# A change to a kernel

A Trainium2 kernel in raw Bass. Each change is traced through the code before it is run; then its result is given, and at the end why.

## The kernel

This version passes the check below. Parts that the changes do not touch are left out, as marked.

~~~python
import concourse.bass as bass
from concourse import mybir
from contextlib import ExitStack
F32 = mybir.dt.float32
BF16 = mybir.dt.bfloat16
U32 = mybir.dt.uint32
ALU = mybir.AluOpType
ACT = mybir.ActivationFunctionType
AX = mybir.AxisListType
P = 128
BATCH, SEQ, C = 4, 1024, 128
T = BATCH * SEQ
# ... lines 13 to 19 left out
class Chain:
    def __init__(self, eng, sem, base=0):
        self.eng, self.sem, self.base, self.n = eng, sem, base, 0
    def link(self, ins):
        self.n += 1
        ins.then_inc(self.sem, 1)
        self.eng.wait_ge(self.sem, self.base + self.n)
# ... lines 27 to 37 left out
    def sb(self, name, shape, dt=F32):
        return self.ctx.enter_context(self.nc.sbuf_tensor(f"{self.name}_{name}", shape, dt))
    def ps(self, name, shape=(P, 512), dt=F32):
        return self.ctx.enter_context(self.nc.psum_tensor(f"{self.name}_{name}", list(shape), dt))
    def sem(self, name):
        self.sems.append(self.nc.alloc_semaphore(f"{self.name}_{name}"))
        return self.sems[-1]
class Norm:
    def __init__(self, nc, s, X, XN, XT, ident, banks):
        self.nc, self.X, self.XN, self.XT, self.ident, self.banks = nc, X, XN, XT, ident, banks
# ... lines 48 to 52 left out
    def vector(self, dve):
# ... lines 54 to 61 left out
        v.tensor_tensor(dev[:], stats[:, :, 1], stats[:, :, 4], ALU.subtract).then_inc(self.chain, 1)
# ... lines 63 to 72 left out
        for i in range(NT):
            v.tensor_scalar(self.XN[:, i], self.X[:, i], mean[:, i:i + 1], self.rstd[:, i:i + 1], ALU.subtract, ALU.mult).then_inc(self.xn_ready, 1)
# ... lines 75 to 89 left out
def descending_rank(nc, c, rank, tmp, v, n):
    c.link(nc.vector.memset(rank[:], 0.0))
    for j in range(n):
        other = v[:, :, j:j + 1]
        if j:
            c.link(nc.vector.tensor_tensor(tmp[:, :, :j], other.to_broadcast([P, v.shape[1], j]), v[:, :, :j], ALU.is_gt))
            c.link(nc.vector.tensor_tensor(rank[:, :, :j], rank[:, :, :j], tmp[:, :, :j], ALU.add))
        if j < n - 1:
            m = n - 1 - j
            c.link(nc.vector.tensor_tensor(tmp[:, :, j + 1:], other.to_broadcast([P, v.shape[1], m]), v[:, :, j + 1:], ALU.is_ge))
            c.link(nc.vector.tensor_tensor(rank[:, :, j + 1:], rank[:, :, j + 1:], tmp[:, :, j + 1:], ALU.add))
def mixer_and_top2(nc, X, XN, XT, ident, x_dram, in_proj_w, A_log, B_mat, C_mat, out_proj_w, ln_w, ln_b, gate_w, gate_b, w1, b1, w2, b2):
    DI, DS = B_mat.shape
# ... lines 103 to 118 stand in the diff
    tr_use = {}
    def use_tr(*names):
        for name in names:
            tr_use[name] = len(tr_use)
# ... lines 123 to 132 left out
    wT_dram = nc.dram_tensor("top2_weights", [E, T], F32).ap()
    with Stage(nc, "mix") as s:
        wiT = s.sb("wiT", [P, 2 * CT * P])
        woT = s.sb("woT", [P, CT, C])
# ... lines 137 to 143 stand in the diff
        wi = q[:, 0:2 * CT * C // 2].rearrange("p (k c) a -> p k (c a)", k=2 * CT)
# ... lines 145 to 162 stand in the diff
        b1s = s.sb("b1s", [P, NH])
        w2s = s.sb("w2s", [P, NH, C])
        b2s = s.sb("b2s", [E, C])
        stats = s.sb("stats", [P, TPB, 6])
# ... lines 167 to 178 left out
        oT = s.sb("oT", [P, 2, GROUP])
        pj, po, ph = ([s.ps(f"{n}{k}") for k in range(2)] for n in ("pj", "po", "ph"))
        acc, tr = s.ps("acc"), s.ps("tr")
        w_in, c_in, w_mm, w_copied, exp_ready, pj_mm, pj_used, scanned, y_ready = (s.sem(n) for n in (
# ... lines 183 to 189 stand in the diff
            "logits_mm", "shifted", "ex_ready", "w_ready", "wt_mm", "wt_copied", "up_mm", "relu_done", "h_ready", "down_mm"))
        acc_mm, o_copied, moe_added = (s.sem(n) for n in ("acc_mm", "o_copied", "moe_added"))
        aff_in, istats_done, ivar_ready, istd_ready, ixn_ready, tr_mm, tr_free = (s.sem(n) for n in (
            "aff_in", "istats_done", "ivar_ready", "istd_ready", "ixn_ready", "tr_mm", "tr_free"))
# ... lines 194 to 196 left out
        with nc.Block() as block:
# ... lines 198 to 229 left out
            def _(pe):
# ... lines 231 to 327 left out
                for k in range(CT):
                    last = nc.tensor.transpose(pj[1][:, k * P:(k + 1) * P], wo[:, k * P:(k + 1) * P], ident[:])
                last.then_inc(w_mm, 1)
# ... lines 331 to 466 left out
            def _(pool):
# ... lines 468 to 477 left out
                    xt = X[:, n * TPG:(n + 1) * TPG]
                    nc.gpsimd.tensor_tensor(xt, xt, XN[:, n * TPG:(n + 1) * TPG], ALU.add).then_inc(moe_added, 1)
                def largest(b):
# ... lines 481 to 486 stand in the diff
                    for m in range(GPB * NH):
                        weigh(b * GPB * NH + m)
                        if m == REACH and b + 2 < BATCH:
# ... lines 490 to 494 left out
                add_out(NG - 1)
                pool.wait_ge(moe_added, NG)
            @block.vector
# ... lines 498 to 524 stand in the diff
                    dr, ct = divmod(k, CT)
                    src = xs[:, ct] if dr == 0 else xs[:, ct, ::-1]
                    c.link(nc.vector.tensor_tensor_scan(S[:, k, LEAD:], decay[:].to_broadcast([P, SEQ]), src, 0.0, ALU.mult, ALU.add))
                def reaches(b):
                    dve.sem_inc(scanned, 1)
                    c.link(redu(mx[:], S[:, :, LEAD:].rearrange("p k (c t) -> p k c t", t=CHUNK), AX.X, ALU.max, apply_absolute_value=True))
                    for dr in range(2):
                        last = tt(reach[:, dr * CT:(dr + 1) * CT], absB[:].unsqueeze(2).to_broadcast([P, CT, NCHUNK, DS]),
                                  mx[:, dr * CT:(dr + 1) * CT].unsqueeze(3).to_broadcast([P, CT, NCHUNK, DS]), ALU.mult)
# ... lines 534 to 558 stand in the diff
                        nc.vector.bn_stats(istats[:, t], X[:, b * TPB + t]).then_inc(istats_done, 1)
                    dve.wait_ge(istats_done, (b + 1) * TPB + 1)
                    c.link(tt(imean[:], istats[:, :, 1], istats[:, :, 4], ALU.add))
                    c.link(tt(idev[:], istats[:, :, 1], istats[:, :, 4], ALU.subtract))
# ... lines 563 to 566 left out
                    stt(ivar[:], ivar[:], 1.0 / C, idev[:], ALU.mult, ALU.add).then_inc(ivar_ready, 1)
                def normalise_in(b):
                    dve.wait_ge(istd_ready, b + 1)
                    c.link(nc.vector.reciprocal(irstd[:], idev[:]))
                    for t in range(TPB):
                        i = b * TPB + t
# ... lines 573 to 596 stand in the diff
                        else:
                            ins.then_inc(y_ready, 1)
                            dve.wait_ge(y_ready, b + 1)
                def add_mixed(b):
# ... lines 601 to 609 left out
                    c.link(tt(dev[:], stats[:, :, 1], stats[:, :, 4], ALU.subtract))
# ... lines 611 to 614 left out
                    stt(var[:], var[:], 1.0 / C, dev[:], ALU.mult, ALU.add).then_inc(var_ready, 1)
                def normalise(b):
                    dve.wait_ge(std_ready, b + 1)
                    c.link(nc.vector.reciprocal(rstd[:], dev[:]))
                    for t in range(TPB):
                        i = b * TPB + t
                        ts(XN[:, i], X[:, i], mean[:, t:t + 1], rstd[:, t:t + 1], ALU.subtract, ALU.mult).then_inc(xn_ready, 1)
                def route(b):
                    dve.wait_ge(logits_mm, b + 1)
                    c.link(tt(lg[:], po[0][:, 0:TPB * E].rearrange("p (t e) -> p t e", e=E), gb[:].unsqueeze(1).to_broadcast([P, TPB, E]), ALU.add))
                    c.link(redu(red[:], lg[:], AX.X, ALU.max))
                    tt(lg[:], lg[:], red[:].to_broadcast([P, TPB, E]), ALU.subtract).then_inc(shifted, 1)
                    dve.wait_ge(ex_ready, b + 1)
                    descending_rank(nc, c, rank, tmp, ex, E)
                    c.link(redu(red[:], ex[:], AX.X, ALU.add))
                    c.link(nc.vector.reciprocal(red[:], red[:]))
                    c.link(tt(ex[:], ex[:], red[:].to_broadcast([P, TPB, E]), ALU.mult))
                    stt(lg[:], rank[:], 1.5, ex[:], ALU.is_lt, ALU.mult).then_inc(w_ready, 1)
# ... lines 633 to 636 left out
                dve.wait_ge(c_in, 48)
                dve.wait_ge(exp_ready, 1)
                c.link(ts(al[:], al[:], -BOUND, -0.01, ALU.max, ALU.min))
                c.link(ts(decay[:], al[:, 0, 0:1], -1.0, None, ALU.mult))
# ... lines 641 to 649 stand in the diff
                c.link(ts(absB[:], B[:], -1.0, None, ALU.mult))
# ... lines 651 to 662 stand in the diff
                reaches(0)
                statistics_in(1)
                gains(0)
# ... lines 666 to 689 left out
def relu_attention(nc, X, XN, XT, ident, Wq, Wk, Wv):
# ... lines 691 to 697 left out
    with Stage(nc, "attn") as s:
# ... lines 699 to 702 left out
        mask = s.sb("mask", [P, GROUP])
# ... lines 704 to 721 left out
        with nc.Block() as block:
# ... lines 723 to 727 left out
            def _(pool):
                nc.gpsimd.memset(zeros[:], 0.0).then_inc(mask_made, 1)
                nc.gpsimd.memset(mask[:], 1.0 / SEQ).then_inc(mask_made, 1)
                pool.wait_ge(mask_made, 2)
                nc.gpsimd.affine_select(out=mask[:], in_=mask[:], compare_op=ALU.is_ge, fill=0.0, base=0,
# ... lines 733 to 735 left out
                with pool.Fori(0, BATCH) as b:
                    pool.wait_ge(head_done, b * H + 2)
                    nc.gpsimd.tensor_copy(xb[:], XT[:, bass.ds(b * SEQ, SEQ)]).then_inc(xb_ready, 1)
                    with pool.Fori(0, H // 2) as h2:
                        for par in range(2):
                            hh = b * H + h2 * 2 + par
                            pool.wait_ge(head_done, hh + 1)
                            nc.gpsimd.tensor_copy(wqk_f[:, par:par + 1], wqk[:, bass.ds(h2 * 2 + par, 1)]).then_inc(wqk_ready, 1)
            @block.tensor
            def _(pe):
                pe.wait_ge(w_in, 48)
                for h in range(H):
                    nc.tensor.matmul(sc[h // 4][:, (h % 4) * C:(h % 4 + 1) * C], wq[:, h], wk[:, h], start=True, stop=True)
                    last = nc.tensor.transpose(sc[2 + h // 4][:, (h % 4) * C:(h % 4 + 1) * C], wv[:, h], ident[:])
                last.then_inc(w_mm, 1)
# ... lines 751 to 754 left out
                pe.sem_inc(head_done, 2)
                with pe.Fori(0, BATCH) as b:
# ... lines 757 to 759 left out
                    for half in range(2):
                        nc.tensor.matmul(op[half][:], ident[:], XT[:, bass.ds(b * SEQ + half * GROUP, GROUP)], start=True, stop=False)
                    with pe.Fori(0, H // 2) as h2:
                        for par in range(2):
# ... lines 764 to 766 left out
                            for half in range(2):
                                nc.tensor.matmul(qp[half][:], wqk_f[:, par], XT[:, bass.ds(b * SEQ + half * GROUP, GROUP)],
                                                 start=True, stop=True).then_inc(q_mm, 1)
                            for m in range(KT):
                                ins = nc.tensor.matmul(sc[2 + m // TPG][:, (m % TPG) * C:(m % TPG + 1) * C], xb[:, m * P:(m + 1) * P],
                                                       wvT[:, bass.ds(h, 1), :].rearrange("p a c -> p (a c)"), start=True, stop=True)
# ... lines 773 to 804 left out
            def _(act):
# ... lines 806 to 811 left out
                with act.Fori(0, BATCH) as b:
                    with act.Fori(0, H // 2) as h2:
# ... lines 814 to 827 left out
            def _(dve):
# ... lines 829 to 833 left out
                dve.sem_inc(x_added, 1)
                with dve.Fori(0, BATCH) as b:
                    with dve.Fori(0, H // 2) as h2:
                        for par in range(2):
# ... lines 838 to 843 left out
                            for k, (_, _, _, w, on_diag) in enumerate(BLOCKS):
                                if on_diag:
                                    dve.wait_ge(s_mm, hh * NB + (k + 1))
                                    nc.vector.scalar_tensor_tensor(sim[:, par, k, 0:w], sc[k % SC][:, 0:w], 0.0, mask[:, 0:w],
# ... lines 848 to 850 left out
                    for half in range(2):
                        dve.wait_ge(t_mm, b * 2 + (half + 1))
                        xt = X[:, bass.ds(b * KT + half * TPG, TPG), :]
                        nc.vector.tensor_tensor(xt, sc[half][:].rearrange("p (t c) -> p t c", c=C), xt, ALU.add).then_inc(x_added, 1)
                dve.wait_ge(x_added, 2 * BATCH + 1)
def moe_grouped(nc, X, XN, XT, ident, router_w, bias, up_w, down_w, shared_up, shared_down):
    E, I = router_w.shape[0], up_w.shape[2]
    G, TOPG, K = 8, 4, 8
    EG = E // G
# ... lines 860 to 871 left out
    with Stage(nc, "grp") as s:
# ... lines 873 to 881 left out
        m1, m2, cnt, rank, tmp = (s.sb(n, [P, TPG, G]) for n in ("m1", "m2", "cnt", "rank", "tmp"))
        top = s.sb("top", [P, TPG, K])
        one = s.sb("one", [P, TPG, 1])
# ... lines 885 to 894 left out
        up_mm, relu_done, sq_done, h_done, down_mm, o_copied, tr_mm, x_added, ch = (s.sem(n) for n in (
# ... lines 896 to 899 left out
        with nc.Block() as block:
# ... lines 901 to 1033 left out
            def _(dve):
                c = Chain(dve, ch)
                tt, ts, stt, red = nc.vector.tensor_tensor, nc.vector.tensor_scalar, nc.vector.scalar_tensor_tensor, nc.vector.tensor_reduce
# ... lines 1037 to 1040 left out
                def rank_step(a, b):
                    for q in range(a, b):
                        other = m1[:, :, q:q + 1]
                        if q:
                            c.link(tt(tmp[:, :, :q], other.to_broadcast([P, TPG, q]), m1[:, :, :q], ALU.is_gt))
                            c.link(tt(rank[:, :, :q], rank[:, :, :q], tmp[:, :, :q], ALU.add))
                        if q < G - 1:
                            c.link(tt(tmp[:, :, q + 1:], other.to_broadcast([P, TPG, G - 1 - q]), m1[:, :, q + 1:], ALU.is_ge))
                            c.link(tt(rank[:, :, q + 1:], rank[:, :, q + 1:], tmp[:, :, q + 1:], ALU.add))
                def route_step(g, k):
                    sg_ = sg[:, g * TPG:(g + 1) * TPG]
                    thr = top[:, :, K - 1:K].to_broadcast([P, TPG, E])
                    if k == 0:
                        dve.wait_ge(sg_ready, g + 1)
                        c.link(tt(sfc[:], sg_, bs[:].unsqueeze(1).to_broadcast([P, TPG, E]), ALU.add))
                        c.link(red(flat(m1), grp(sfc), AX.X, ALU.max))
                    elif k == 1:
                        c.link(tt(grp(eq), grp(sfc), bcast(flat(m1), EG), ALU.is_equal))
# ... lines 1059 to 1073 left out
                    elif k == 9:
                        for i in range(TPG):
                            nc.vector.max(top[:, i], v2[:, i]).then_inc(ch, 1)
                        c.n += TPG
                        dve.wait_ge(ch, c.n)
# ... lines 1079 to 1094 left out
                    elif k == 13:
# ... lines 1096 to 1098 left out
                        dve.sem_inc(c_ready, 1)
# ... lines 1100 to 1128 left out
def selective_scan(nc, X, XN, XT, ident, in_proj_w, conv_w, conv_b, x_proj_w, A_log, D, out_proj_w):
    DI, TAPS = conv_w.shape[0], conv_w.shape[2]
    CT = DI // P
    N = A_log.shape[0]
    PAD = TAPS - 1
    L = 64
# ... lines 1135 to 1138 left out
    ROW = 1 + 2 * N
# ... lines 1140 to 1142 left out
    with Stage(nc, "ssm") as s:
# ... lines 1144 to 1156 left out
        after = s.sb("after", [P, P])
        ones = s.sb("ones", [P, P])
        halves = s.sb("halves", [P, TPB, HALF])
        steps = s.sb("steps", [P, 8])
# ... lines 1161 to 1188 left out
        G = s.sb("G", [P, 2, GROUP])
# ... lines 1190 to 1205 left out
        E_ready, EB_ready, bc_mm, G_ready, sum_mm, Mt_ready, y_mm, y_ready, out_mm, x_added, ch, ach = (s.sem(n) for n in (
# ... lines 1207 to 1211 left out
        with nc.Block() as block:
# ... lines 1213 to 1224 left out
            def _(pool):
# ... lines 1226 to 1230 left out
                nc.gpsimd.memset(steps[:], 1.0).then_inc(made, 1)
# ... lines 1232 to 1236 left out
                def keep(t, pattern, base, mult):
                    nc.gpsimd.affine_select(out=t, in_=t, compare_op=ALU.is_ge, fill=0.0, base=base, pattern=pattern, channel_multiplier=mult).then_inc(made, 1)
# ... lines 1239 to 1249 left out
                for part in range(3):
                    pool.wait_ge(made, 19 + 4 * part)
                    for h in range(HALF):
                        base = -(h * 4 * N + part * N)
                        nc.gpsimd.affine_select(out=selC[:, :, h * L:(h + 1) * L], in_=selC[:, :, h * L:(h + 1) * L], compare_op=ALU.not_equal, fill=1.0,
                                                base=base, pattern=[[-1, N], [0, L]], channel_multiplier=1).then_inc(made, 1)
                        nc.gpsimd.affine_select(out=selR[:, h], in_=selR[:, h], compare_op=ALU.not_equal, fill=1.0,
                                                base=base, pattern=[[0, P // N], [-1, N]], channel_multiplier=1).then_inc(made, 1)
# ... lines 1258 to 1265 left out
                def states(b):
                    for n in range(N):
# ... lines 1268 to 1271 left out
                        nc.gpsimd.tensor_tensor(EB[:, n % 2].rearrange("p (i t) -> p i t", t=L), E[:, n % 2].rearrange("p (i t) -> p i t", t=L),
                                                bcast(Bt[:, b % 2, :, n], L), ALU.mult).then_inc(EB_ready, 1)
# ... lines 1274 to 1280 left out
            def _(pe):
# ... lines 1282 to 1284 left out
                for k in range(CT):
                    nc.tensor.transpose(pj[1][:, k * P:(k + 1) * P], wo[:, k * P:(k + 1) * P], ident[:])
                    last = nc.tensor.transpose(sm[:, k * P:k * P + ROW], wx[:, k * P:(k + 1) * P], ident[0:ROW, 0:ROW])
                last.then_inc(w_mm, 1)
# ... lines 1289 to 1293 left out
                def project(b, n):
# ... lines 1295 to 1300 left out
                    at = b * SEQ + half * GROUP
                    nc.tensor.matmul(pj[n % 2][:], wiT[:, k * P:(k + 1) * P], XT[:, at:at + GROUP], start=True, stop=True).then_inc(pj_mm, 1)
                def front(b):
# ... lines 1304 to 1334 left out
                    nc.tensor.matmul(sm[:, TPB * ROW:TPB * ROW + TPB], after[:], delta[:, par], start=True, stop=True).then_inc(suf_mm, 1)
# ... lines 1336 to 1408 left out
                def states(b):
# ... lines 1410 to 1420 left out
                    for n in range(N):
                        pe.wait_ge(G_ready, b * N + n + 1)
                        nc.tensor.matmul(acc[:], ident[:], G[:, n % 2], start=(n == 0), stop=(n == N - 1)).then_inc(sum_mm, 1)
# ... lines 1424 to 1439 left out
            def _(act):
# ... lines 1441 to 1447 left out
                nc.scalar.activation(wxT[:], sm[:, 0:CT * P].rearrange("p (k c) -> p k c", c=P)[:, :, 0:ROW], ACT.Copy).then_inc(w_copied, 1)
# ... lines 1449 to 1529 left out
            def _(dve):
                c = Chain(dve, ch)
                tt, ts, stt = nc.vector.tensor_tensor, nc.vector.tensor_scalar, nc.vector.scalar_tensor_tensor
# ... lines 1533 to 1559 left out
                def front(b):
# ... lines 1561 to 1564 left out
                    stt(delta[:, par], raw[:, :, 0], 0.0, e1[:], ALU.max, ALU.add).then_inc(delta_ready, 1)
# ... lines 1566 to 1570 left out
                    stt(C3[:, par], b1[:], low2[:], q1[:], ALU.mult, ALU.add).then_inc(C_ready, 1)
# ... lines 1572 to 1574 left out
                    tt(wa[:], negA[:].unsqueeze(1).to_broadcast([P, TPB, N]), bcast(sm[:, TPB * ROW:TPB * ROW + TPB], N), ALU.mult).then_inc(wa_done, 1)
                    if b:
                        dve.wait_ge(Pd_ready, b)
                    for g in range(2):
                        dve.wait_ge(inc_mm, 2 * b + g + 1)
                        c0, m = g * CPG, CPG - g
                        total = (tp[0] if g == 0 else sm)[:].rearrange("p (c t) -> p c t", t=L)[:, 0:m, L - 1]
                        tt(pa[:, :, c0 + 1:c0 + 1 + m], bcast(negA[:], m), total.unsqueeze(1).to_broadcast([P, N, m]), ALU.mult).then_inc(pa_done, 1)
# ... lines 1583 to 1600 left out
                def states(b):
                    for n in range(N):
# ... lines 1603 to 1607 left out
                        tt(G[:, n % 2], cb[n % 2][:], EB[:, n % 2], ALU.mult).then_inc(G_ready, 1)
                        beside(b - 1, n)
                def mask(b):
# ... lines 1611 to 1613 left out
                    tt(Mt[:].rearrange("p i (h t) -> p i h t", h=HALF), acc[:].rearrange("p (i t) -> p i t", t=L).unsqueeze(2).to_broadcast([P, TPB, HALF, L]),
                       le[:].rearrange("p (h t) -> p h t", h=HALF).unsqueeze(1).to_broadcast([P, TPB, HALF, L]), ALU.mult).then_inc(Mt_ready, 1)
                def skip(b, k, g):
                    m = b * 4 + k * 2 + g
                    at = slice(g * GROUP, (g + 1) * GROUP)
                    dve.wait_ge(y_mm, m + 1)
                    stt(yt[:, k, at], xc[:, b, k, at], Ds[:, k:k + 1], tp[g][:], ALU.mult, ALU.add).then_inc(yt_half, 1)
# ... lines 1621 to 1651 left out
def capacity_route(nc, X, XN, XT, ident, router_w, idx, capacity, prefetch):
    E = router_w.shape[0]
    with Stage(nc, "route") as s:
# ... lines 1655 to 1660 left out
        before = s.sb("before", [P, P])
# ... lines 1662 to 1668 left out
        ahead_ready, cnt_mm, cnt_ready, cntT_mm, ch = (s.sem(n) for n in (
            "ahead_ready", "cnt_mm", "cnt_ready", "cntT_mm", "vector_chain"))
        norm = Norm(nc, s, X, XN, XT, ident, bank[2:4])
        with nc.Block() as block:
# ... lines 1673 to 1677 left out
            def _(pool):
                nc.gpsimd.memset(before[:], LEAST).then_inc(made, 1)
                nc.gpsimd.iota(number[:], pattern=[[P, NT]], base=(E - 1) * capacity, channel_multiplier=1).then_inc(made, 1)
                for e in range(E):
                    nc.gpsimd.memset(first[:, e:e + 1], float((e - 1) * capacity)).then_inc(made, 1)
# ... lines 1683 to 1734 left out
            def _(dve):
                c = Chain(dve, ch)
                tt, ts, stt, redu = nc.vector.tensor_tensor, nc.vector.tensor_scalar, nc.vector.scalar_tensor_tensor, nc.vector.tensor_reduce
# ... lines 1738 to 1741 left out
                tt(lg[:], lg[:], red[:].to_broadcast([P, NT, E]), ALU.subtract).then_inc(shifted, 1)
# ... lines 1743 to 1751 left out
                for i in range(NT):
# ... lines 1753 to 1759 left out
                    stt(ahead[:, i % 2, a:b], pb[:, a:b], p_i, before[:], ALU.subtract, ALU.is_lt).then_inc(ahead_ready, 1)
# ... lines 1761 to 1778 left out
def moe_capacity(nc, X, XN, XT, ident, idx, ys_dram, load_next, router_w, W1, b1, W2, b2):
    E, F = W1.shape[0], W1.shape[2]
    KT = F // P
    CAP, ROWS = capacity_rows(E)
# ... lines 1783 to 1789 left out
    with Stage(nc, "cap") as s:
# ... lines 1791 to 1810 left out
        with Stage(nc, "experts") as s1:
# ... lines 1812 to 1822 left out
            with nc.Block() as block:
                @block.gpsimd
                def _(pool):
                    pool.wait_ge(cleared, 16 * (E - 1))
                    for i in range(NT):
                        nc.gpsimd.indirect_dma_start(xs_dram, bass.IndirectOffsetOnAxis(ap=idx[:, i:i + 1], axis=0), XN[:, i], None).then_inc(sent, 16)
# ... lines 1829 to 1938 left out
def delta_rule(nc, X, XN, XT, ident, idx, ys_dram, routed_experts, W_qkvb, W_o, ln_g, ln_b, next_gate_w, gates):
    S = BATCH
    D_ = 64
    NH = W_o.shape[1] // D_
    JT = SEQ // P
# ... lines 1944 to 1958 left out
    ROWS = NORM + 2 * S
# ... lines 1960 to 1962 left out
    with Stage(nc, "delta") as s:
# ... lines 1964 to 1971 left out
        with Stage(nc, "wload") as s1:
# ... lines 1973 to 1978 left out
            w_in, w_mm, w_copied, wb_zero, x_added, stats_done, var_ready, std_ready, xn_ready, t_mm, xt_ready, ch = (s1.sem(n) for n in (
# ... lines 1980 to 1992 left out
            with nc.Block() as block:
# ... lines 1994 to 1998 left out
                def _(pool):
                    for i in range(NT):
                        nc.gpsimd.indirect_dma_start(XN[:, i], None, ys_dram, bass.IndirectOffsetOnAxis(ap=idx[:, i:i + 1], axis=0)).then_inc(back_in[i // TPG], 16)
# ... lines 2002 to 2009 left out
                def _(pe):
# ... lines 2011 to 2018 left out
                    for part in range(3):
                        for a in range(NCH):
                            last = nc.tensor.transpose(pw[part * 2 + a // 4][:, (a % 4) * P:(a % 4 + 1) * P], wn[:, part, a], ident[:])
                    last.then_inc(w_mm, 1)
# ... lines 2023 to 2033 left out
                def _(act):
# ... lines 2035 to 2041 left out
                    def weights(part):
                        for half in range(2):
# ... lines 2044 to 2047 left out
                            for sh in range(SHIFTS):
# ... lines 2049 to 2051 left out
                                last = nc.scalar.activation(dst[..., 0:D_ - sh], src[..., sh:], ACT.Copy)
                            last.then_inc(w_copied, 1)
# ... lines 2054 to 2071 left out
                def _(dve):
                    c = Chain(dve, ch)
                    tt, ts, stt = nc.vector.tensor_tensor, nc.vector.tensor_scalar, nc.vector.scalar_tensor_tensor
                    def statistics(g):
# ... lines 2076 to 2082 left out
                        tt(mean[:, own], stats[:, own, 1], stats[:, own, 4], ALU.add).then_inc(ch, 1)
                        tt(dev[:, own], stats[:, own, 1], stats[:, own, 4], ALU.subtract).then_inc(ch, 1)
                        tt(var[:, own], stats[:, own, 2], stats[:, own, 5], ALU.add).then_inc(ch, 1)
                        c.n += 3
                        dve.wait_ge(ch, c.n)
                        ts(mean[:, own], mean[:, own], 0.5, None, ALU.mult).then_inc(ch, 1)
                        stt(dev[:, own], dev[:, own], 0.25, dev[:, own], ALU.mult, ALU.mult).then_inc(ch, 1)
                        c.n += 2
                        dve.wait_ge(ch, c.n)
                        stt(var[:, own], var[:, own], 1.0 / C, dev[:, own], ALU.mult, ALU.add).then_inc(var_ready, 1)
# ... lines 2093 to 2107 left out
        with Stage(nc, "dots") as s1:
# ... lines 2109 to 2148 left out
            with nc.Block() as block:
                @block.gpsimd
                def _(pool):
                    pool.wait_ge(h_out, 16)
                    for I in range(NI):
                        for pos in made_by["pool"]:
# ... lines 2155 to 2158 left out
                            at = 0
# ... lines 2160 to 2246 left out
                def _(dve):
                    tt, stt = nc.vector.tensor_tensor, nc.vector.scalar_tensor_tensor
# ... lines 2249 to 2279 left out
        with Stage(nc, "alg") as s1:
# ... lines 2281 to 2290 left out
            b_mm, b_ready, ch, alpha_ready, alpha_mm = (s1.sem(n) for n in ("b_mm", "b_ready", "vector_chain", "alpha_ready", "alpha_mm"))
            with nc.Block() as block:
# ... lines 2293 to 2296 left out
                def _(pe):
                    for par in range(2):
                        for jj in range(JT // 2):
                            last = nc.tensor.matmul(pb[jj * Q32:(jj + 1) * Q32, :], wb2[:, par], XTj[:, :, 2 * jj + par], start=(par == 0), stop=(par == 1))
                    last.then_inc(b_mm, 1)
                    for (t, r), i in PAIRS.items():
                        pe.wait_ge(alpha_ready, i + 1)
                        last = nc.tensor.transpose(pa[i // 4][:, (i % 4) * P:(i % 4 + 1) * P], alphaT[:, i], ident[:])
# ... lines 2305 to 2384 left out
        with Stage(nc, "out") as s1:
# ... lines 2386 to 2394 left out
            total, away, spread, dev, rstd, shift = (s1.sb(n, [P, JT, S]) for n in ("total", "away", "spread", "dev", "rstd", "shift"))
# ... lines 2396 to 2409 left out
            with nc.Block() as block:
# ... lines 2411 to 2558 left out
                def _(dve):
# ... lines 2560 to 2566 left out
                    ts, stt = nc.vector.tensor_scalar, nc.vector.scalar_tensor_tensor
# ... lines 2568 to 2650 left out
def sinkhorn_gates(nc, ident, v, coef):
# ... lines 2652 to 2655 left out
    ROWS = BATCH * E
    EIGHT = 8
    OB = 4
    with Stage(nc, "sink") as s:
        ones = s.sb("ones", [P, P])
        vp = s.sb("vp", [P, TPB, BATCH, E])
        col = s.sb("col", [P, BATCH, E])
        row = s.sb("row", [P, NT])
        rowm = s.sb("rowm", [P, NT, 1])
        place = s.sb("place", [P, SEQ])
# ... lines 2666 to 2668 left out
        left = s.sb("left", [ROWS, 2, SEQ])
# ... lines 2670 to 2677 left out
        sp_, ct, rk = s.ps("sums"), s.ps("chosenT"), s.ps("rank")
        made, v_ready, sums_mm, vt_mm, left_ready, spot_ready, chosen_mm, hit_ready = (s.sem(n) for n in (
            "made", "v_ready", "sums_mm", "vt_mm", "left_ready", "spot_ready", "chosen_mm", "hit_ready"))
        rank_mm, best_ready, consts, vp_ready, ch = (s.sem(n) for n in ("rank_mm", "best_ready", "consts", "vp_ready", "vector_chain"))
        with nc.Block() as block:
# ... lines 2683 to 2714 left out
            def _(dve):
                c = Chain(dve, ch)
                tt, ts, stt, redu = nc.vector.tensor_tensor, nc.vector.tensor_scalar, nc.vector.scalar_tensor_tensor, nc.vector.tensor_reduce
# ... lines 2718 to 2736 left out
                for k in range(TAKEN // EIGHT):
                    top = best[:, k * EIGHT:(k + 1) * EIGHT]
# ... lines 2739 to 2773 left out
        out_mm, vec_added, part_ready, pool_added, ch, fold, x_out = (s.sem(n) for n in (
            "out_mm", "vec_added", "part_ready", "pool_added", "vector_chain", "fold", "x_out"))
# ... lines 2776 to 2836 left out
        X = s.sb("x", [P, NT, C])
# ... lines 2838 to 2885 left out
~~~

## The check

Each version is built for the chip and then run in the instruction-level simulator with its race detector on. The run must end, and the outputs must be finite and agree with the reference within bounds. A version can fail by a data race, a semaphore race, a deadlock, NaN or inf, wrong values, a read of memory that it has not written, or a refusal by the build. The simulator fills memory that was never written with NaN and refuses most reads of bytes that still belong to an earlier tile.

## Change 1, to the kernel above

~~~diff
--- before.py
+++ after.py
@@ -103,16 +103,21 @@
     CT = DI // P
     NSEG = 2 * CT
     BOUND = 10.0
-    QUAD = 4
+    QUAD, EIGHT, PARTY = 4, 8, 16
     E, H = w1.shape[0], w1.shape[2]
     HT = H // P
     NH = E * HT
     TPB = SEQ // P
     GPB = SEQ // GROUP
     HB, RB, CB = 5, 3, 6
-    LEAD, CHUNK = 32, 256
+    LEAD, CHUNK = 32, 128
     NCHUNK = SEQ // CHUNK
     WINDOW, ROW = LEAD + CHUNK, LEAD + SEQ
+    ENTRIES = NSEG * DS
+    RADIX = 128
+    STEP = CHUNK * RADIX
+    SINGLE, SEVERAL = NCHUNK * STEP, 2 * NCHUNK * STEP
+    LAST_CODE = ((NSEG - 1) * ROW + SEQ - CHUNK) * RADIX + RADIX - 1
     LAG = 3
     OUT_COPY_AT, OUT_TURN_AT = 2, 5
     LAST_TURN, NORM_IN, PROJECT, MIXED, GATES, STD, TURN_IN, LOGITS, EXP, REACH, SPREAD_W = 1, 2, 4, 9, 10, 13, 15, 18, 21, 20, 27
@@ -137,7 +142,7 @@
         al, B, Cm, absB, nCB, lim = (s.sb(n, [P, CT, DS]) for n in ("al", "B", "Cm", "absB", "nCB", "lim"))
         gain = s.sb("gain", [P, CT])
         decay = s.sb("decay", [P, 1])
-        limS, nCBS = (s.sb(n, [P, NSEG, DS]) for n in ("limS", "nCBS"))
+        limS, nCBS = (s.sb(n, [P, 1 + ENTRIES]) for n in ("limS", "nCBS"))
         d0 = s.sb("d0", [P, SEQ, 2])
         d1 = s.sb("d1", [P, SEQ, 2])
         q = s.sb("q", [P, SEQ, 2])
@@ -145,18 +150,19 @@
         wo = q[:, SEQ // 2:SEQ // 2 + DI // 2].rearrange("p c a -> p (c a)")
         xs, gate, y = (s.sb(n, [P, CT, SEQ]) for n in ("xs", "gate", "y"))
         S = s.sb("S", [P, NSEG, ROW])
-        G = s.sb("G", [P, NSEG, SEQ])
+        G = s.sb("G", [P, NSEG, ROW])
         S_flat, G_flat = S[:].rearrange("p k t -> p (k t)"), G[:].rearrange("p k t -> p (k t)")
         mx = s.sb("mx", [P, NSEG, NCHUNK])
         reach = s.sb("reach", [P, NSEG, NCHUNK, DS])
         most = s.sb("most", [P, NSEG * NCHUNK * DS])
-        bit = s.sb("bit", [1, NSEG, DS])
-        place = s.sb("place", [1, NSEG, NCHUNK, DS])
-        flags, placed = (s.sb(n, [1, NSEG, NCHUNK, DS]) for n in ("flags", "placed"))
-        count, place_f, one, many = (s.sb(n, [1, NSEG, DS]) for n in ("count", "place_f", "one", "many"))
-        mask_f = s.sb("mask_f", [1, 2, NSEG])
-        masks = s.sb("masks", [1, 2, NSEG], mybir.dt.int32)
-        places = s.sb("places", [1, NSEG * DS], mybir.dt.int32)
+        bit, first_code, several = (s.sb(n, [1, NSEG, DS]) for n in ("bit", "first_code", "several"))
+        place, flags = (s.sb(n, [1, NSEG, NCHUNK, DS]) for n in ("place", "flags"))
+        total, found = (s.sb(n, [1, NSEG, DS]) for n in ("total", "found"))
+        left = s.sb("left", [1, 2, ENTRIES])
+        listed = s.sb("listed", [1, ENTRIES])
+        mask_f = s.sb("mask_f", [1, 1 + NSEG])
+        masks = s.sb("masks", [1, 1 + NSEG], mybir.dt.int32)
+        codes = s.sb("codes", [1, ENTRIES], mybir.dt.int32)
         gw = s.sb("gw", [P, E])
         gb = s.sb("gb", [P, E])
         w1s = s.sb("w1s", [P, E, H])
@@ -183,7 +189,8 @@
             "w_in", "c_in", "w_mm", "w_copied", "exp_ready", "pj_mm", "pj_used", "scanned", "y_ready"))
         reach_ready, most_ready, out_mm, x_added, ch, apart = (s.sem(n) for n in (
             "reach_ready", "most_ready", "out_mm", "x_added", "vector_chain", "apart"))
-        fix = [s.sem(f"fix{b}") for b in range(BATCH)]
+        fix, bounded, traced = ([s.sem(f"{n}{b}") for b in range(BATCH)] for n in ("fix", "bounded", "traced"))
+        tables = s.sem("tables")
         gates_in, w1_in, w2_in, stats_done, var_ready, std_ready, xn_ready = (s.sem(n) for n in (
             "gates_in", "w1_in", "w2_in", "stats_done", "var_ready", "std_ready", "xn_ready"))
         logits_mm, shifted, ex_ready, w_ready, wt_mm, wt_copied, up_mm, relu_done, h_ready, down_mm = (s.sem(n) for n in (
@@ -481,6 +488,13 @@
                     pool.wait_ge(reach_ready, b + 1)
                     pool.sem_inc(apart, 1)
                     nc.gpsimd.partition_all_reduce(most[:], reach[:].rearrange("p s c d -> p (s c d)"), P, bass.bass_isa.ReduceOp.max).then_inc(most_ready, 1)
+                for c_ in range(NCHUNK):
+                    nc.gpsimd.memset(place[:, :, c_], float(SINGLE + c_ * STEP))
+                for d in range(DS):
+                    nc.gpsimd.memset(bit[:, :, d:d + 1], float(1 << d))
+                    for k in range(NSEG):
+                        last = nc.gpsimd.memset(first_code[:, k, d:d + 1], float(k * ROW * RADIX + k * DS + d + 1))
+                last.then_inc(tables, 1)
                 largest(0)
                 largest(1)
                 for b in range(BATCH):
@@ -498,27 +512,49 @@
             def _(dve):
                 c = Chain(dve, ch)
                 tt, ts, stt, redu = nc.vector.tensor_tensor, nc.vector.tensor_scalar, nc.vector.scalar_tensor_tensor, nc.vector.tensor_reduce
-                def correct(b, k, d, many):
+                last_at = [nc.alloc_register(mybir.EngineType.DVE, f"last_at{i}") for i in range(QUAD)]
+                last_col = [nc.alloc_register(mybir.EngineType.DVE, f"last_col{i}") for i in range(QUAD)]
+                def none_pending():
+                    for i in range(QUAD):
+                        dve.reg_mov(last_at[i], 0)
+                        dve.reg_mov(last_col[i], 0)
+                def add_pending(b):
+                    for i in range(QUAD):
+                        at = dve.snap(last_at[i], min_val=0, max_val=(NSEG - 1) * ROW + SEQ - CHUNK)
+                        col = dve.snap(last_col[i], min_val=0, max_val=ENTRIES)
+                        gk = G_flat[:, bass.ds(at, CHUNK)]
+                        last = stt(gk, q[:, i * WINDOW + LEAD:(i + 1) * WINDOW, 1], nCBS[:, bass.ds(col, 1)], gk, ALU.mult, ALU.add)
+                    last.then_inc(bounded[b], 1)
+                def correct_four(b, n):
+                    code = [dve.value_load(codes[0:1, bass.ds(n * QUAD + i, 1)], min_val=0, max_val=LAST_CODE) for i in range(QUAD)]
+                    dve.wait_ge(traced[b], n + 1)
+                    add_pending(b)
+                    for i in range(QUAD):
+                        dve.reg_mov(last_at[i], code[i] >> 7)
+                        dve.reg_mov(last_col[i], code[i] & (RADIX - 1))
+                    for i in range(QUAD):
+                        at = dve.snap(last_at[i], min_val=0, max_val=(NSEG - 1) * ROW + SEQ - CHUNK)
+                        col = dve.snap(last_col[i], min_val=0, max_val=ENTRIES)
+                        sk, L = S_flat[:, bass.ds(at, WINDOW)], limS[:, bass.ds(col, 1)]
+                        ts(d1[:, i * WINDOW:(i + 1) * WINDOW, 0], sk, -1.0, L, ALU.mult, ALU.add)
+                        last = ts(d1[:, i * WINDOW:(i + 1) * WINDOW, 1], sk, L, None, ALU.add)
+                    last.then_inc(bounded[b], 1)
+                    dve.wait_ge(bounded[b], n * 2 + 2)
+                    nc.vector.tensor_tensor_scan(q[:, 0:QUAD * WINDOW].rearrange("p t a -> p (t a)"), d0[:, 0:QUAD * WINDOW].rearrange("p t a -> p (t a)"),
+                                                 d1[:, 0:QUAD * WINDOW].rearrange("p t a -> p (t a)"), 0.0, ALU.mult, ALU.min).then_inc(traced[b], 1)
+                def correct_row(b, k, d):
                     n = k * DS + d
-                    done = (many * NSEG * DS + n) * 3
-                    if many:
-                        steps, lead = SEQ, 0
-                        sk = S_flat[:, bass.ds(k * ROW + LEAD, SEQ)]
-                        gk = G_flat[:, bass.ds(k * SEQ, SEQ)]
-                    else:
-                        steps, lead = WINDOW, LEAD
-                        at = dve.value_load(places[0:1, bass.ds(n, 1)], min_val=0, max_val=SEQ - CHUNK)
-                        sk = S_flat[:, bass.ds(k * ROW + at, WINDOW)]
-                        gk = G_flat[:, bass.ds(k * SEQ + at, CHUNK)]
-                    L = limS[:].rearrange("p k d -> p (k d)")[:, bass.ds(n, 1)]
-                    w = nCBS[:].rearrange("p k d -> p (k d)")[:, bass.ds(n, 1)]
-                    ts(d1[:, 0:steps, 0], sk, -1.0, L, ALU.mult, ALU.add)
-                    ts(d1[:, 0:steps, 1], sk, L, None, ALU.add).then_inc(fix[b], 1)
+                    done = n * 3
+                    sk = S_flat[:, bass.ds(k * ROW + LEAD, SEQ)]
+                    gk = G_flat[:, bass.ds(k * ROW, SEQ)]
+                    L, w = limS[:, bass.ds(n + 1, 1)], nCBS[:, bass.ds(n + 1, 1)]
+                    ts(d1[:, :, 0], sk, -1.0, L, ALU.mult, ALU.add)
+                    ts(d1[:, :, 1], sk, L, None, ALU.add).then_inc(fix[b], 1)
                     dve.wait_ge(fix[b], done + 1)
-                    nc.vector.tensor_tensor_scan(q[:, 0:steps].rearrange("p t a -> p (t a)"), d0[:, 0:steps].rearrange("p t a -> p (t a)"),
-                                                 d1[:, 0:steps].rearrange("p t a -> p (t a)"), 0.0, ALU.mult, ALU.min).then_inc(fix[b], 1)
+                    nc.vector.tensor_tensor_scan(q[:].rearrange("p t a -> p (t a)"), d0[:].rearrange("p t a -> p (t a)"),
+                                                 d1[:].rearrange("p t a -> p (t a)"), 0.0, ALU.mult, ALU.min).then_inc(fix[b], 1)
                     dve.wait_ge(fix[b], done + 2)
-                    stt(gk, q[:, lead:steps, 1], w, gk, ALU.mult, ALU.add).then_inc(fix[b], 1)
+                    stt(gk, q[:, :, 1], w, gk, ALU.mult, ALU.add).then_inc(fix[b], 1)
                 def scan(b, k):
                     if k % CT == 0:
                         dve.wait_ge(pj_used, 8 * b + 4)
@@ -534,25 +570,34 @@
                     last.then_inc(reach_ready, 1)
                 def gains(b):
                     for k in range(NSEG):
-                        c.link(ts(G[:, k], S[:, k, LEAD:], gain[:, k % CT:k % CT + 1], None, ALU.mult))
+                        c.link(ts(G[:, k, 0:SEQ], S[:, k, LEAD:], gain[:, k % CT:k % CT + 1], None, ALU.mult))
                 def take_masks(b):
                     dve.wait_ge(most_ready, b + 1)
-                    c.link(ts(flags[:], most[0:1].rearrange("p (s c d) -> p s c d", c=NCHUNK, d=DS), BOUND * 0.999, None, ALU.is_gt))
-                    tt(placed[:], flags[:], place[:], ALU.mult).then_inc(ch, 1)
-                    redu(count[:], flags[:].rearrange("p s c d -> p s d c"), AX.X, ALU.add).then_inc(ch, 1)
+                    if b == 0:
+                        dve.wait_ge(tables, 1)
+                    c.link(stt(flags[:], most[0:1].rearrange("p (s c d) -> p s c d", c=NCHUNK, d=DS), BOUND * 0.999, place[:], ALU.is_gt, ALU.mult))
+                    c.link(redu(total[:], flags[:].rearrange("p s c d -> p s d c"), AX.X, ALU.add))
+                    stt(several[:], total[:], float(SEVERAL), bit[:], ALU.is_ge, ALU.mult).then_inc(ch, 1)
+                    c.link(stt(found[:], total[:], float(SEVERAL), total[:], ALU.is_lt, ALU.mult))
+                    c.n += 1
+                    dve.wait_ge(ch, c.base + c.n)
+                    redu(mask_f[:, 1:], several[:], AX.X, ALU.add).then_inc(ch, 1)
+                    stt(several[:], found[:], 0.0, first_code[:], ALU.is_gt, ALU.mult).then_inc(ch, 1)
                     c.n += 2
                     dve.wait_ge(ch, c.base + c.n)
-                    redu(place_f[:], placed[:].rearrange("p s c d -> p s d c"), AX.X, ALU.add).then_inc(ch, 1)
-                    stt(one[:], count[:], 1.0, bit[:], ALU.is_equal, ALU.mult).then_inc(ch, 1)
-                    stt(many[:], count[:], 1.5, bit[:], ALU.is_gt, ALU.mult).then_inc(ch, 1)
-                    c.n += 3
+                    redu(mask_f[:, 0:1], mask_f[:, 1:], AX.X, ALU.add).then_inc(ch, 1)
+                    tt(left[:, 0].rearrange("p (s d) -> p s d", d=DS), found[:], several[:], ALU.add).then_inc(ch, 1)
+                    c.n += 2
                     dve.wait_ge(ch, c.base + c.n)
-                    redu(mask_f[:, 0], one[:], AX.X, ALU.add).then_inc(ch, 1)
-                    redu(mask_f[:, 1], many[:], AX.X, ALU.add).then_inc(ch, 1)
-                    nc.vector.tensor_copy(places[:], place_f[:].rearrange("p s d -> p (s d)")).then_inc(ch, 1)
-                    c.n += 3
-                    dve.wait_ge(ch, c.base + c.n)
-                    c.link(nc.vector.tensor_copy(masks[:], mask_f[:]))
+                    nc.vector.tensor_copy(masks[:], mask_f[:]).then_inc(ch, 1)
+                    c.n += 1
+                    for i in range(ENTRIES // EIGHT):
+                        top = listed[:, i * EIGHT:(i + 1) * EIGHT]
+                        c.link(nc.vector.max(top, left[:, i % 2]))
+                        if i + 1 < ENTRIES // EIGHT:
+                            c.link(nc.vector.match_replace(left[:, (i + 1) % 2], top, left[:, i % 2], 0.0))
+                    c.link(ts(listed[:], listed[:], float(SINGLE), 0.0, ALU.subtract, ALU.max))
+                    c.link(nc.vector.tensor_copy(codes[:], listed[:]))
                 def statistics_in(b):
                     dve.wait_ge(x_in[b], 16)
                     for t in range(TPB):
@@ -573,24 +618,42 @@
                         ts(XN[:, i], X[:, i], imean[:, t:t + 1], irstd[:, t:t + 1], ALU.subtract, ALU.mult).then_inc(ixn_ready, 1)
                 def corrections(b):
                     dve.sem_inc(apart, 1)
-                    for many in range(2):
+                    dve.sem_inc(traced[b], 1)
+                    none_pending()
+                    with dve.Fori(0, ENTRIES // PARTY) as party:
+                        leader = dve.value_load(codes[0:1, bass.ds(party * PARTY, 1)], min_val=0, max_val=LAST_CODE)
+                        with dve.If(leader > 0):
+                            with dve.Fori(0, PARTY // QUAD) as four:
+                                correct_four(b, party * (PARTY // QUAD) + four)
+                            dve.sem_inc(apart, 1)
+                        with dve.Else():
+                            dve.sem_inc(traced[b], PARTY // QUAD)
+                            dve.sem_inc(bounded[b], 2 * (PARTY // QUAD))
+                    dve.wait_ge(traced[b], ENTRIES // QUAD + 1)
+                    add_pending(b)
+                    dve.wait_ge(bounded[b], 2 * (ENTRIES // QUAD) + 1)
+                    any_row = dve.value_load(masks[0:1, 0:1], min_val=0, max_val=NSEG * (2 ** DS - 1))
+                    with dve.If(any_row > 0):
                         with dve.Fori(0, NSEG) as k:
-                            mask = dve.value_load(masks[0:1, many, bass.ds(k, 1)], min_val=0, max_val=2 ** DS - 1)
+                            mask = dve.value_load(masks[0:1, bass.ds(k + 1, 1)], min_val=0, max_val=2 ** DS - 1)
                             for quad in range(DS // QUAD):
                                 with dve.If((mask & (((1 << QUAD) - 1) << (quad * QUAD))) > 0):
                                     for d in range(quad * QUAD, (quad + 1) * QUAD):
                                         with dve.If((mask & (1 << d)) > 0):
-                                            correct(b, k, d, many)
+                                            correct_row(b, k, d)
                                         with dve.Else():
                                             dve.sem_inc(fix[b], 3)
                                     dve.sem_inc(apart, 1)
                                 with dve.Else():
                                     dve.sem_inc(fix[b], 3 * QUAD)
+                        dve.sem_inc(apart, 1)
+                    with dve.Else():
+                        dve.sem_inc(fix[b], 3 * ENTRIES)
                 def gated(b):
                     dve.wait_ge(pj_used, 8 * b + 8)
-                    dve.wait_ge(fix[b], 2 * NSEG * DS * 3)
+                    dve.wait_ge(fix[b], NSEG * DS * 3)
                     for ct in range(CT):
-                        c.link(tt(y[:, ct], G[:, ct], G[:, CT + ct, ::-1], ALU.add))
+                        c.link(tt(y[:, ct], G[:, ct, 0:SEQ], G[:, CT + ct, SEQ - 1::-1], ALU.add))
                         ins = tt(y[:, ct], y[:, ct], gate[:, ct], ALU.mult)
                         if ct < CT - 1:
                             c.link(ins)
@@ -641,9 +704,6 @@
                 c.link(ts(d0[:, :, 0], al[:, 0, 0:1].to_broadcast([P, SEQ]), 1.0, None, ALU.mult))
                 c.link(nc.vector.memset(d0[:, :, 1], -1.0))
                 c.link(nc.vector.memset(S[:, :, 0:LEAD], 0.0))
-                for c_ in range(NCHUNK):
-                    last = nc.vector.memset(place[:, :, c_], float(c_ * CHUNK))
-                c.link(last)
                 c.link(stt(nCB[:], Cm[:], -0.5, B[:], ALU.mult, ALU.mult))
                 c.link(redu(gain[:], nCB[:], AX.X, ALU.add))
                 c.link(ts(gain[:], gain[:], -1.0, None, ALU.mult))
@@ -651,12 +711,12 @@
                 c.link(tt(absB[:], absB[:], B[:], ALU.max))
                 c.link(ts(lim[:], absB[:], 1e-30, None, ALU.max))
                 c.link(nc.vector.reciprocal(lim[:], lim[:]))
+                nc.vector.memset(limS[:, 0:1], 1.0)
+                nc.vector.memset(nCBS[:, 0:1], 0.0)
                 for dr in range(2):
-                    c.link(ts(limS[:, dr * CT:(dr + 1) * CT], lim[:], BOUND, None, ALU.mult))
-                    c.link(nc.vector.tensor_copy(nCBS[:, dr * CT:(dr + 1) * CT], nCB[:]))
-                for d in range(DS):
-                    last = nc.vector.memset(bit[:, :, d:d + 1], float(1 << d))
-                c.link(last)
+                    half = slice(1 + dr * CT * DS, 1 + (dr + 1) * CT * DS)
+                    c.link(ts(limS[:, half], lim[:].rearrange("p k d -> p (k d)"), BOUND, None, ALU.mult))
+                    c.link(nc.vector.tensor_copy(nCBS[:, half], nCB[:].rearrange("p k d -> p (k d)")))
                 dve.wait_ge(gates_in, 32)
                 for k in range(NSEG):
                     scan(0, k)
~~~

### Trace

1. The hunks in order.
 - Constants: `CHUNK` 256 to 128, new `EIGHT, PARTY`, `ENTRIES`, `RADIX`, `STEP`, `SINGLE`, `SEVERAL`, `LAST_CODE`.
 - Buffers: `limS`, `nCBS` become `[P, 1 + ENTRIES]`; `G` gets rows of `ROW`; one-row tables `first_code`, `several`, `total`, `found`, `left`, `listed`, `codes` replace the old ones.
 - Semaphores: `bounded`, `traced` per batch, and `tables`.
 - Pool: fills `place`, `bit`, `first_code`.
 - Vector: `add_pending`, `correct_four` and `correct_row` replace `correct`; `take_masks` builds a sorted code list; `corrections` walks it; `gated` reads the new `G`; setup memsets column 0 of `limS` and `nCBS`.

2. Sizes. `DI, DS` come from an unprinted shape. `scan` waits for `pj_used` at `8 * b + 4` and `gated` at `8 * b + 8`. With two groups of 512 per row of tiles, four increments for `xs` and four for `gate` give CT = 2, so NSEG = 4. With DS = 16 as a trial value, ENTRIES = 64. ROW = 1056, NCHUNK = 8, WINDOW = 160.

3. Does the code arithmetic separate one flag from several? STEP = 16384, SINGLE = 131072, SEVERAL = 262144. One flag gives 131072 to 245760, below SEVERAL. Two distinct chunks give at least 278528. With k = 3, `first_code` ends at 405504 + 64, and the sum is at most 651328, below 2^24, so fp32 holds it exactly. Subtracting SINGLE leaves `(k*ROW + c*CHUNK)*128 + col`, col 1 to 64; an empty entry clamps to 0. `LAST_CODE` = 4064 * 128 + 127 bounds it.

4. Are the dynamic slices inside the buffers? The largest `at` is 4064. `S_flat` ends at 4064 + 160 = 4224 = 4 * 1056, exactly its length. `G_flat` ends at 4192. Column 64 is the last of 65. `G[:, CT + ct, SEQ - 1::-1]` covers 1023 down to 0. Bounds close.

5. Who writes the tables? Pool's last memset increments `tables`, and `take_masks(0)` waits for 1 before using `place`, `bit` or `first_code`. The earlier memsets carry no increment, so the wait rests on Pool's work completing in order; each core has its own share, and all sixty-odd are small and on partition 0, served by core 0. That leaves no cross-core question.

6. `take_masks` counts. `several` increments `ch` without touching `c.n`; the following `c.link` raises `c.n` by one and waits for a value which the first instruction can meet. Then `c.n += 1` and a second wait ask for both. Both increments are on Vector, and the full count is required before `mask_f` reads. The next pair reads `several` and then overwrites it with no wait between: `redu(mask_f[:, 1:], several[:]...` then `stt(several[:], found[:]...`. This is write-after-read on one strict FIFO engine, the later write trailing the earlier reads; the Trainium skill's VectorE page measures read-after-write as unsafe and does not say this order is. It stays a lesser doubt. The `max`/`match_replace` ladder alternates `left[:, 0]` and `left[:, 1]`, each linked, for eight trips.

7. `corrections` counts. `traced` starts with 1. For n = 0: wait 1, `add_pending` gives `bounded` 1, the `ts` group gives 2, wait 2, scan gives `traced` 2. For n = 7: wait 8, `bounded` 15 and 16. For n = 15: wait 16, `bounded` 32, `traced` 17. A skipped party adds 4 and 8, the same amounts. The end waits for `traced` 17 and `bounded` 33. `fix` gets 192 on either branch, and `gated` waits for `NSEG * DS * 3` = 192. No hang here.

8. `q` and `d1` reuse: the scan writes `q` only after `bounded` has counted the previous `add_pending`, and `d1` is rewritten only after `traced` has counted the scan. Both close.

9. What do the four additions inside `add_pending` touch? `none_pending()` sets all of `last_at` and `last_col` to 0. So the first call in batch 0 issues, for i = 0, 1, 2, 3, `stt(gk, q[...], nCBS[:, bass.ds(col, 1)], gk, ...)` with `gk = G_flat[:, 0:128]` each time. Only the fourth carries `.then_inc(bounded[b], 1)`. Instruction i = 1 reads the 128 columns that i = 0 has just written. Is there a wait between? The loop body holds two `snap` calls and the `stt`, nothing that waits. The snaps are register work and await no Vector completion.

10. Does queue order cover it? In the Trainium skill's VectorE page, the drain does not make a same-engine read-after-write safe: without a semaphore, the tail of a tile just written was read stale. The surrounding code also links every such dependence, as in `c.link(tt(rank...))`. The old `correct` was covered too, its next `wait_ge(fix[b], done + 1)` counting the previous `stt`. Here nothing covers the pair.

11. Is this limited to padding? No. Two entries with the same segment and chunk but different `d` differ only in the low seven bits of the code. Sorting puts them side by side, so both land in one four and update the same `gk`. The padding case is certain on every run: with no codes at all, the final `add_pending(b)` after the loop still issues the four on columns 0 to 127.

12. What is in `q` at the first call? The index ranges are [32:160], [192:320], [352:480], [512:640] in component 1. With CT = 2, `wi` fills `q[:, 0:256]` and `wo` fills `q[:, 512:640]`. No printed line writes 256 to 511 before the first scan, which comes after `add_pending`. So i = 1 reads 256 to 319 unwritten and i = 2 reads 352 to 479 unwritten. The weight is 0 from `nCBS[:, 0:1]`, but the read is still one of memory that the version has not written, a failure that the check lists. Some initialisation could sit in left-out lines, though the printed setup has none.

13. Remaining places. `nc.vector.memset(limS[:, 0:1], 1.0)` and its neighbour carry no increment, but linked Vector instructions follow them long before use. `correct_row` waits for its own `fix` counts, and the list's last addition is waited for at `bounded` 33 before it. The one-row buffers and G grow by a few KiB at most; the total cannot be formed.

14. Weighing. Two faults meet in the same call, the first `add_pending` of batch 0. The unordered read-modify-write of `G_flat[:, 0:128]` occurs on every schedule and depends on no left-out size. The unwritten part of `q` depends on CT = 2 and gives a read of unwritten memory if the run gets past it. The race detector is expected to stop on the second `stt` of the four, with the unwritten read as the nearest alternative.

Verdict before the run: it fails with a data race (chance of passing: 7 in 100).

### Result

The version failed with a data race.

~~~text
RaceCondition: Single-core race (core 0)
WRITE(mix_several) without proper synchronization with prior op READ(mix_several) which is DVE instruction #84, but this WRITE is only synchronized with DVE instructions through #83.
Prior Instruction I-2416 : DVE TensorReduce wait:S[mix_vector_chain]>=43 out=[dt.float32@mix_mask_f_set+1:[[5, 1], [1, 4]]] in=[dt.float32@mix_several_set:[[64, 1], [16, 4], [1, 16]]] op=AluOpType.add axis=AxisListType.X  update:S[mix_vector_chain]++1
Current Instruction I-2417 : DVE TensorScalarPtr out=[dt.float32@mix_several_set:[[64, 1], [1, 64]]] in=[dt.float32@mix_found_set:[[64, 1], [1, 64]], 0, dt.float32@mix_first_code_set:[[64, 1], [1, 64]]] op0=AluOpType.is_gt reverse0=False op1=AluOpType.mult reverse1=False apply_transpose=False is_tensor_scalar_addr=False is_scalar_tensor_tensor=True is_tensor_tensor_scan=False negate_second_output=False  update:S[mix_vector_chain]++1
~~~

## Trying a fix

The message sets a WRITE of mix_several, I-2417, against the READ in I-2416, DVE instruction #84; the write is synchronized only through #83. I-2416 is redu(mask_f[:, 1:], several[:]); the change reuses several as the output of the next stt, while the first wait counting both comes after it. Step 6 saw this pair but set it aside. A wait must stand between them, so both are linked, and the pair above gets exact links too. The same slip is in add_pending: four stt update gk, which is the same G_flat[:, 0:128] at the first call, and only the fourth increments bounded. Each needs an increment and a wait before the next, making five increments per four entries. As step 12 notes, q[:, 256:512] is also unwritten then, so q needs zeros first.

~~~diff
--- before.py
+++ after.py
@@ -519,15 +519,16 @@
                         dve.reg_mov(last_at[i], 0)
                         dve.reg_mov(last_col[i], 0)
-                def add_pending(b):
+                def add_pending(b, done):
                     for i in range(QUAD):
                         at = dve.snap(last_at[i], min_val=0, max_val=(NSEG - 1) * ROW + SEQ - CHUNK)
                         col = dve.snap(last_col[i], min_val=0, max_val=ENTRIES)
                         gk = G_flat[:, bass.ds(at, CHUNK)]
-                        last = stt(gk, q[:, i * WINDOW + LEAD:(i + 1) * WINDOW, 1], nCBS[:, bass.ds(col, 1)], gk, ALU.mult, ALU.add)
-                    last.then_inc(bounded[b], 1)
+                        stt(gk, q[:, i * WINDOW + LEAD:(i + 1) * WINDOW, 1], nCBS[:, bass.ds(col, 1)], gk, ALU.mult, ALU.add).then_inc(bounded[b], 1)
+                        if i + 1 < QUAD:
+                            dve.wait_ge(bounded[b], done + (i + 1))
                 def correct_four(b, n):
                     code = [dve.value_load(codes[0:1, bass.ds(n * QUAD + i, 1)], min_val=0, max_val=LAST_CODE) for i in range(QUAD)]
                     dve.wait_ge(traced[b], n + 1)
-                    add_pending(b)
+                    add_pending(b, n * (QUAD + 1))
                     for i in range(QUAD):
                         dve.reg_mov(last_at[i], code[i] >> 7)
@@ -540,5 +541,5 @@
                         last = ts(d1[:, i * WINDOW:(i + 1) * WINDOW, 1], sk, L, None, ALU.add)
                     last.then_inc(bounded[b], 1)
-                    dve.wait_ge(bounded[b], n * 2 + 2)
+                    dve.wait_ge(bounded[b], n * (QUAD + 1) + (QUAD + 1))
                     nc.vector.tensor_tensor_scan(q[:, 0:QUAD * WINDOW].rearrange("p t a -> p (t a)"), d0[:, 0:QUAD * WINDOW].rearrange("p t a -> p (t a)"),
                                                  d1[:, 0:QUAD * WINDOW].rearrange("p t a -> p (t a)"), 0.0, ALU.mult, ALU.min).then_inc(traced[b], 1)
@@ -578,12 +579,8 @@
                     c.link(stt(flags[:], most[0:1].rearrange("p (s c d) -> p s c d", c=NCHUNK, d=DS), BOUND * 0.999, place[:], ALU.is_gt, ALU.mult))
                     c.link(redu(total[:], flags[:].rearrange("p s c d -> p s d c"), AX.X, ALU.add))
-                    stt(several[:], total[:], float(SEVERAL), bit[:], ALU.is_ge, ALU.mult).then_inc(ch, 1)
+                    c.link(stt(several[:], total[:], float(SEVERAL), bit[:], ALU.is_ge, ALU.mult))
                     c.link(stt(found[:], total[:], float(SEVERAL), total[:], ALU.is_lt, ALU.mult))
-                    c.n += 1
-                    dve.wait_ge(ch, c.base + c.n)
-                    redu(mask_f[:, 1:], several[:], AX.X, ALU.add).then_inc(ch, 1)
-                    stt(several[:], found[:], 0.0, first_code[:], ALU.is_gt, ALU.mult).then_inc(ch, 1)
-                    c.n += 2
-                    dve.wait_ge(ch, c.base + c.n)
+                    c.link(redu(mask_f[:, 1:], several[:], AX.X, ALU.add))
+                    c.link(stt(several[:], found[:], 0.0, first_code[:], ALU.is_gt, ALU.mult))
                     redu(mask_f[:, 0:1], mask_f[:, 1:], AX.X, ALU.add).then_inc(ch, 1)
                     tt(left[:, 0].rearrange("p (s d) -> p s d", d=DS), found[:], several[:], ALU.add).then_inc(ch, 1)
@@ -620,4 +617,6 @@
                     dve.sem_inc(apart, 1)
                     dve.sem_inc(traced[b], 1)
+                    if b == 0:
+                        c.link(nc.vector.memset(q[:, 0:QUAD * WINDOW], 0.0))
                     none_pending()
                     with dve.Fori(0, ENTRIES // PARTY) as party:
@@ -629,8 +628,8 @@
                         with dve.Else():
                             dve.sem_inc(traced[b], PARTY // QUAD)
-                            dve.sem_inc(bounded[b], 2 * (PARTY // QUAD))
+                            dve.sem_inc(bounded[b], (QUAD + 1) * (PARTY // QUAD))
                     dve.wait_ge(traced[b], ENTRIES // QUAD + 1)
-                    add_pending(b)
-                    dve.wait_ge(bounded[b], 2 * (ENTRIES // QUAD) + 1)
+                    add_pending(b, (ENTRIES // QUAD) * (QUAD + 1))
+                    dve.wait_ge(bounded[b], (ENTRIES // QUAD) * (QUAD + 1) + QUAD)
                     any_row = dve.value_load(masks[0:1, 0:1], min_val=0, max_val=NSEG * (2 ** DS - 1))
                     with dve.If(any_row > 0):
~~~

The links order the read of several before its rewrite. With 64 entries, bounded gains 5 per four, 80 over the loop or through skipped parties, then 4, matching the final wait for 84. The memset of q follows projections that likely wait for the weight transposes, so it should not meet a PE read. Remaining risks are registers for the three added runtime waits, and a numerical or ordering fault not yet reached. Chance of passing: 72 in 100.

The patched version passed the check.

The pass confirms the whole patch in the simulator; no hunk was tested alone, and the patched version was not run on a chip. It cures the reported fault by ordering the read before the overwrite. It also adds waits that no dependence asks for: `found` now waits for `several`, and additions to separate chunks wait for each other. The memset covers `q` 0 to 639, more than the gap; that it comes after the weight transposes rests on left-out lines.

## Why change 1 failed

The message supplies the rule, here for two Vector compute instructions: a write needs proven completion of an earlier read of the same bytes, even on the same engine. Before the change, `take_masks` wrote `one` and `many`, and no instruction in a group overwrote what another read.

Harm on a chip is unclear. The Trainium skill's PSUM page calls the Vector queue strict FIFO. A later write overtaking the reduction's reads looks unlikely; not run.

The trace in hindsight. The forecast was right. Its cause was not: step 14 says the detector is "expected to stop on the second `stt` of the four", but it stopped in `take_masks`, which produces the `codes` that `corrections` reads. Step 6 found the exact pair and is false in "It stays a lesser doubt".
Step 5, "all sixty-odd": 8 + 16 + 64 = 88 memsets. Step 11, "so both land in one four": adjacent codes can straddle two fours.
The message confirms step 2's sizes, NSEG = 4 and DS = 16.
The overlapping additions of steps 9 and 10 are real in the code, but no run reported them; the patched version waits on `bounded` between them. Step 12's gap, which rests partly on left-out lines, was not reported either; the patched version zeroes that part of `q` before the first addition.

To carry over. When a change reuses a scratch buffer inside a group of Vector instructions that share one later wait, check that every earlier reader of the same bytes is covered before the overwrite, for example by an explicit drain or by a wait that counts its own increment or that of a later compute instruction on the engine; under this detector queue order alone does not replace it.
